# Repacking of the query and key parts into six slots, and a new order for the attention pipeline's shared-bank work, operand loads and phase boundaries

A Trainium2 kernel in raw Bass, reviewed for correctness before it was run.

## The reference

~~~python
import numpy as np
import jax
import jax.numpy as jnp
def _softmax(x, axis=-1):
    return jax.nn.softmax(x, axis=axis)
def _gelu(x):
    return jax.nn.gelu(x, approximate=True)
def _silu(x):
    return jax.nn.silu(x)
def _sigmoid(x):
    return jax.nn.sigmoid(x)
def _layernorm(x, axis=-1, eps=1e-05):
    m = jnp.mean(x, axis=axis, keepdims=True)
    v = jnp.var(x, axis=axis, keepdims=True)
    return (x - m) / jnp.sqrt(v + eps)
def _scatter_add(tgt, idx, src, axis=0):
    return tgt.at[idx].add(src)
def _segment_sum(src, seg, n):
    return jax.ops.segment_sum(src, seg, n)
kernel_name = 'mk_vit_tower_d1_tok_img1024_r4_cdf952'
def setup_inputs(seed: int=0):
    np.random.seed(seed)
    _w = jnp.asarray
    def _rec_inputs():
        import jax
        import jax.numpy as jnp
        _rk = jax.random.key(seed)
        x = jax.random.uniform(jax.random.fold_in(_rk, 1), (16, 3, 256, 256), jnp.float32, 0.0, 1)
        return x
    x = _rec_inputs()
    def _L0_tok_setup():
        import jax, jax.numpy as jnp
        import numpy as np
        _GRAY_W = (0.2989, 0.587, 0.114)
        key = jax.random.key(seed)
        x = jax.random.uniform(key, (32, 3, 256, 256), dtype=jnp.float32)
        sx = jnp.array([[-3.0, 0.0, 3.0], [-10.0, 0.0, 10.0], [-3.0, 0.0, 3.0]], dtype=jnp.float32)
        scharr = jnp.stack([sx, sx.T])[:, None, :, :]
        return {'x': x, 'scharr': scharr}
    _L0_tok_all = _L0_tok_setup()
    _L0_tok_in = {k: v for k, v in _L0_tok_all.items() if k in ('scharr',)}
    del _L0_tok_all
    def _L0_attn_setup():
        import math
        import jax, jax.numpy as jnp
        import numpy as np
        D_MODEL = 256
        N_HEADS = 16
        D_K = D_MODEL // N_HEADS
        D_C = 64
        B, S = (2, 512)
        key = jax.random.key(seed)
        ks = jax.random.split(key, 7)
        sd = lambda fan_in: 1.0 / math.sqrt(fan_in)
        return {'x': jax.random.normal(ks[0], (B, S, D_MODEL), dtype=jnp.float32), 'W_dq': jax.random.uniform(ks[1], (D_MODEL, D_C), minval=-sd(D_MODEL), maxval=sd(D_MODEL), dtype=jnp.float32), 'W_uq': jax.random.uniform(ks[2], (D_C, N_HEADS * D_K), minval=-sd(D_C), maxval=sd(D_C), dtype=jnp.float32), 'W_dkv': jax.random.uniform(ks[3], (D_MODEL, D_C), minval=-sd(D_MODEL), maxval=sd(D_MODEL), dtype=jnp.float32), 'W_uk': jax.random.uniform(ks[4], (D_C, N_HEADS * D_K), minval=-sd(D_C), maxval=sd(D_C), dtype=jnp.float32), 'W_uv': jax.random.uniform(ks[5], (D_C, N_HEADS * D_K), minval=-sd(D_C), maxval=sd(D_C), dtype=jnp.float32), 'W_o': jax.random.uniform(ks[6], (N_HEADS * D_K, D_MODEL), minval=-sd(N_HEADS * D_K), maxval=sd(N_HEADS * D_K), dtype=jnp.float32)}
    _L0_attn_all = _L0_attn_setup()
    _L0_attn_in = {k: v for k, v in _L0_attn_all.items() if k in ('W_dq', 'W_uq', 'W_dkv', 'W_uk', 'W_uv', 'W_o')}
    del _L0_attn_all
    def _L0_ffn_setup():
        import jax, jax.numpy as jnp
        import numpy as np
        key = jax.random.key(seed)
        kx, kw = jax.random.split(key)
        x = jax.random.normal(kx, (32, 1024, 256), dtype=jnp.float32)
        weight = jax.random.normal(kw, (256, 256), dtype=jnp.float32) * 0.01
        return {'x': x, 'weight': weight}
    _L0_ffn_all = _L0_ffn_setup()
    _L0_ffn_in = {k: v for k, v in _L0_ffn_all.items() if k in ('weight',)}
    del _L0_ffn_all
    return {'x': x, 'L0_tok_scharr': _L0_tok_in['scharr'], 'L0_attn_W_dq': _L0_attn_in['W_dq'], 'L0_attn_W_uq': _L0_attn_in['W_uq'], 'L0_attn_W_dkv': _L0_attn_in['W_dkv'], 'L0_attn_W_uk': _L0_attn_in['W_uk'], 'L0_attn_W_uv': _L0_attn_in['W_uv'], 'L0_attn_W_o': _L0_attn_in['W_o'], 'L0_ffn_weight': _L0_ffn_in['weight']}
def reference(x, L0_tok_scharr, L0_attn_W_dq, L0_attn_W_uq, L0_attn_W_dkv, L0_attn_W_uk, L0_attn_W_uv, L0_attn_W_o, L0_ffn_weight):
    import jax
    import jax.numpy as jnp
    def _L0_tok_ref(x, scharr):
        import jax, jax.numpy as jnp
        import numpy as np
        _GRAY_W = (0.2989, 0.587, 0.114)
        w = jnp.asarray(_GRAY_W, dtype=x.dtype)
        gray = jnp.einsum('bchw,c->bhw', x, w)[:, None]
        edges = jax.lax.conv_general_dilated(gray, scharr, window_strides=(1, 1), padding='SAME', dimension_numbers=('NCHW', 'OIHW', 'NCHW'))
        abs_edges = jnp.sqrt(jnp.square(edges))
        edge = abs_edges.sum(axis=1) / 2
        return edge
    def _L0_attn_ref(x, W_dq, W_uq, W_dkv, W_uk, W_uv, W_o):
        import math
        import jax, jax.numpy as jnp
        import numpy as np
        D_MODEL = 256
        N_HEADS = 16
        D_K = D_MODEL // N_HEADS
        D_C = 64
        B, S = (2, 512)
        Bx, Sx, _ = x.shape
        c_q = x @ W_dq
        Q = (c_q @ W_uq).reshape(Bx, Sx, N_HEADS, D_K)
        c_kv = x @ W_dkv
        K = (c_kv @ W_uk).reshape(Bx, Sx, N_HEADS, D_K)
        V = (c_kv @ W_uv).reshape(Bx, Sx, N_HEADS, D_K)
        scores = jnp.einsum('bqhd,bkhd->bhqk', Q, K) / math.sqrt(D_K)
        causal = jnp.tril(jnp.ones((Sx, Sx), dtype=bool))
        scores = jnp.where(causal, scores, -jnp.inf)
        attn = jax.nn.softmax(scores, axis=-1)
        out = jnp.einsum('bhqk,bkhd->bqhd', attn, V).reshape(Bx, Sx, N_HEADS * D_K)
        return out @ W_o
    def _L0_ffn_ref(x, weight):
        import jax, jax.numpy as jnp
        import numpy as np
        b_weight = jnp.sign(weight)
        return jnp.einsum('bsi,oi->bso', x, b_weight)
    h = _L0_tok_ref(x, L0_tok_scharr)
    h = h + _L0_attn_ref(_layernorm(h, axis=-1), L0_attn_W_dq, L0_attn_W_uq, L0_attn_W_dkv, L0_attn_W_uk, L0_attn_W_uv, L0_attn_W_o)
    h = h + _L0_ffn_ref(_layernorm(h, axis=-1), L0_ffn_weight)
    return h
_drawn_inputs = setup_inputs
def setup_inputs(seed=0):
    import zlib
    import numpy as np
    out = dict(_drawn_inputs(seed))
    spreads = {}
    factors = {'L0_attn_W_dq': 8.0, 'L0_attn_W_uq': 8.0, 'L0_attn_W_uk': 8.0}
    for name, (base, spread) in spreads.items():
        noise = np.random.default_rng([zlib.crc32(name.encode()), seed]).standard_normal(out[name].shape)
        drawn = base * np.exp(spread * noise) if base else spread * noise
        out[name] = jnp.asarray(drawn.astype(out[name].dtype))
    for name, factor in factors.items():
        out[name] = (out[name] * factor).astype(out[name].dtype)
    return out
~~~

## The kernel before

This version passed the check below.

Parts that the change does not touch are left out, as marked.

~~~python
import concourse.bass as bass
from concourse import mybir
from contextlib import ExitStack
F32 = mybir.dt.float32
BF16 = mybir.dt.bfloat16
ALU = mybir.AluOpType
ACT = mybir.ActivationFunctionType
AX = mybir.AxisListType
P = 128
IMAGES = 16
CH = 3
S = 256
D = 256
T = S // P
DC = 64
H = 16
DK = D // H
GRAY = (0.2989, 0.587, 0.114)
EPS = 1e-5
TAPS = 3
FILTERS = 2
RB = 32
NB = S // RB
RI = RB + TAPS - 1
KC = TAPS * RI
W2 = D + 2
PARTS = 3
SLOTS = 8
SLOTS_OF_PART = (slice(1, 5, 3), slice(2, 6, 3), slice(0, 8, 7))
COPIES = ((1, 3), (5, 6))
RUN = 3
KQ = 2 * RUN * DK
KM = KQ + PARTS
G = 4
NG = H // G
HALF = H // T
VW = 32
MASK = -3.0e38
SCALE = DK ** -0.5
def held(count):
    return max(count, 0) if isinstance(count, int) else count
class At:
    def __init__(self, j, u, off):
        self.n = 2 * j + (u + off)
        self.slot = (u + off) % 2
        self.turn = j + ((u + off) // 2 + 1)
        self.live = not isinstance(self.n, int) or 0 <= self.n < IMAGES
def steps(engine, step, ahead, behind, first=None, last=None):
    first = -ahead if first is None else first
    last = IMAGES - 1 + behind if last is None else last
    lo = (behind + 3) // 2 * 2
    hi = (IMAGES - ahead) // 2 * 2
    for k in range(first, lo):
        step(k // 2, k % 2)
    if last >= hi:
# ... lines 56 to 60 left out
def build(nc, x, scharr, w_dq, w_uq, w_dkv, w_uk, w_uv, w_o, w_ffn, out):
    gray_dram = nc.dram_tensor("gray_padded", [IMAGES, S + 2, W2], F32, kind="Internal").ap()
    parts_dram = nc.dram_tensor("qk_parts", [IMAGES, SLOTS, T, P, S], BF16, kind="Internal").ap()
    attn_dram = nc.dram_tensor("attn_scratch", [IMAGES, S, D], F32, kind="Internal").ap()
    with ExitStack() as ctx:
        def sb(name, shape, dt=F32):
            return ctx.enter_context(nc.sbuf_tensor(name, shape, dt))
        def sem(name):
            return ctx.enter_context(nc.semaphore(name))
# ... lines 70 to 83 left out
        bank = ctx.enter_context(nc.psum_tensor("bank", [P, 8, 512], F32))
# ... lines 85 to 185 left out
        v_done = sem("v_done")
        v_copied = sem("v_copied")
        part0_done = sem("part0_done")
        rest_done = sem("rest_done")
        part1_done = sem("part1_done")
        part2_done = sem("part2_done")
        copies_done = sem("copies_done")
        st_in = [[sem(f"st_in{s}{h}") for h in range(2)] for s in range(2)]
        v_ready = sem("v_ready")
        row_in = [sem(f"row_in{h}") for h in range(2)]
        hi_done = sem("hi_done")
        lo_done = sem("lo_done")
        max_hi_done = sem("max_hi_done")
        max_lo_done = sem("max_lo_done")
        k0_done = sem("k0_done")
        k1_done = sem("k1_done")
        capped = sem("capped")
        exp0_done = sem("exp0_done")
        exp1_done = sem("exp1_done")
        o_done = sem("o_done")
        o_copied = sem("o_copied")
        cut = [sem(f"cut{i}") for i in range(4)]
        mt_done = sem("mt_done")
        mt_copied = sem("mt_copied")
        ot_done = sem("ot_done")
        recip_done = sem("recip_done")
        attn_done = sem("attn_done")
        attn_out = sem("attn_out")
        a_in = [sem(f"a_in{s}") for s in range(2)]
# ... lines 215 to 231 left out
        def _(sp):
            def load_x(a):
                sp.dma_start(x_sb[:, a.slot, :, :, :],
                             x[bass.ds(a.n, 1)].rearrange("a c (t p) w -> p (a c) t w", p=P)
                             ).then_inc(x_in[a.slot], 16)
            def front(j, u):
                later, ahead, done = At(j, u, 4), At(j, u, 2), At(j, u, -3)
                if done.live:
                    sp.wait_ge(part2_done, done.n + 1)
                    sp.sem_inc(passed[0])
                    sp.wait_ge(copies_done, 2 * (done.n + 1))
                    sp.dma_start(parts_dram[bass.ds(done.n, 1)].rearrange("a c t p s -> p (a c t) s"),
                                 parts[:, done.slot, :, :, :].rearrange("p c t s -> p (c t) s")
                                 ).then_inc(parts_out[done.slot], 16)
                if ahead.live:
                    image = ahead.n * ((S + 2) * W2)
                    starts = [image + dx if isinstance(image, int) else sp.snap(image + dx)
                              for dx in range(TAPS)]
                    sp.wait_ge(gray_done, ahead.n + 1)
                    sp.sem_inc(passed[0])
                    sp.dma_start(gray_dram[bass.ds(ahead.n, 1), 1:S + 1, :]
                                 .rearrange("a (t p) w -> p (a t) w", p=P),
                                 gray[:, ahead.slot, :, :]).then_inc(gray_out[ahead.slot], 16)
                    if later.live:
                        load_x(later)
                    sp.wait_ge(filters_done, held(T * (ahead.n - 1)))
                    sp.sem_inc(passed[0])
                    sp.wait_ge(gray_out[ahead.slot], 16 * ahead.turn)
                    sp.sem_inc(passed[0])
                    if isinstance(ahead.n, int) and ahead.n < 2:
                        sp.wait_ge(edges_out, 32)
                        sp.wait_ge(padded, 3)
                    for dx in range(TAPS):
                        sp.dma_start(rows[dx * RI:(dx + 1) * RI, ahead.slot, :, :],
                                     bass.AP(gray_dram.tensor, starts[dx],
                                             [[W2, RI], [RB * W2, NB], [1, D]])
                                     ).then_inc(rows_in[ahead.slot], 16)
            block_of_slot = T * P * S
            def load_operands(a, hf):
                image = a.n * (SLOTS * block_of_slot)
                for st, run, first, stride in ((q_st, 0, 0, 1), (q_st, 1, 1, 1), (k_st, 0, 4, 0), (k_st, 1, 5, 1)):
                    start = image + (first * block_of_slot + hf * P * S)
                    start = start if isinstance(start, int) else sp.snap(start)
                    sp.dma_start(st[run * RUN * DK:(run + 1) * RUN * DK, a.slot, hf * HALF:(hf + 1) * HALF, :],
                                 bass.AP(parts_dram.tensor, start,
                                         [[stride * block_of_slot, RUN], [HALF * S, DK], [1, HALF * S]])
                                 ).then_inc(st_in[a.slot][hf], 16)
            def rows_of_max(a, hf):
                sp.wait_ge(mt_copied, 2 * a.n + hf + 1)
                sp.sem_inc(passed[0])
                sp.dma_start(q_st[KQ:KM, a.slot, hf * HALF:(hf + 1) * HALF, :],
                             max_rows[:, :]).then_inc(row_in[hf], 16)
            def attention(j, u):
                ahead, here, done, past = At(j, u, 1), At(j, u, 0), At(j, u, -1), At(j, u, -2)
                if done.live:
                    rows_of_max(done, 1)
                if ahead.live and not (isinstance(ahead.n, int) and ahead.n < 1):
                    sp.wait_ge(k1_done, held(NG * (ahead.n - 2) + 2))
                    sp.sem_inc(passed[0])
                    load_operands(ahead, 0)
                if here.live:
                    rows_of_max(here, 0)
                if past.live:
                    sp.wait_ge(attn_done, T * (past.n + 1))
                    sp.dma_start(attn_dram[bass.ds(past.n, 1)].rearrange("a (t p) d -> p (a t) d", p=P),
                                 attn[:, :, :]).then_inc(attn_out, 16)
                if ahead.live and not (isinstance(ahead.n, int) and ahead.n < 1):
                    sp.wait_ge(k1_done, held(NG * (ahead.n - 1)))
                    sp.sem_inc(passed[0])
                    load_operands(ahead, 1)
            def tail(j, u):
                ahead, done = At(j, u, 2), At(j, u, -1)
                if ahead.live:
                    sp.wait_ge(at_done, held(ahead.n - 1))
                    if isinstance(ahead.n, int):
                        sp.wait_ge(attn_out, 16 * IMAGES if ahead.n >= 2 else 16 * (ahead.n + 3))
                    sp.dma_start(a_sb[:, ahead.slot, :, :],
                                 attn_dram[bass.ds(ahead.n, 1)].rearrange("a (t p) d -> p (a t) d", p=P)
                                 ).then_inc(a_in[ahead.slot], 16)
                if done.live:
                    sp.wait_ge(z_done, done.n + 1)
                    sp.dma_start(out[bass.ds(done.n, 1)].rearrange("a (t p) d -> p (a t) d", p=P),
                                 z[:, done.slot, :, :]).then_inc(z_out[done.slot], 16)
            load_x(At(0, 0, 0))
            load_x(At(0, 1, 0))
            sp.wait_ge(padded, 1)
            for dx in range(TAPS):
                sp.dma_start(taps[dx * RI:(dx + 1) * RI, :, :].unsqueeze(3),
                             bass.AP(scharr.tensor, scharr.offset + dx,
                                     [[0, RI], [TAPS * TAPS, FILTERS], [TAPS, TAPS], [1, 1]]),
                             allow_slow_non_contiguous=True).then_inc(taps_in, 16)
# ... lines 323 to 326 left out
            sp.dma_start(raw_k[DC:2 * DC, :], w_uk).then_inc(up_in, 16)
            sp.dma_start(w_c[:, :, 0:DC], w_dq.rearrange("(t p) c -> p t c", p=P)).then_inc(weights_in, 16)
            sp.dma_start(w_c[:, :, DC:2 * DC], w_dkv.rearrange("(t p) c -> p t c", p=P)).then_inc(weights_in, 16)
            sp.dma_start(w_v[DC:2 * DC, :], w_uv).then_inc(weights_in, 16)
            sp.dma_start(raw_w, w_ffn.rearrange("(t p) i -> p t i", p=P)).then_inc(ffn_in, 16)
            sp.dma_start(w_out[:, :, :], w_o.rearrange("(t p) n -> p t n", p=P)).then_inc(weights_in, 16)
            steps(sp, front, 4, 3, first=-2, last=IMAGES)
            sp.wait_ge(parts_out[0], 16)
            load_operands(At(0, 0, 0), 0)
            load_operands(At(0, 0, 0), 1)
            for k in (IMAGES + 1, IMAGES + 2):
                front(k // 2, k % 2)
            for s in range(2):
                sp.wait_ge(parts_out[s], 16 * IMAGES // 2)
            steps(sp, attention, 1, 2, first=0)
            steps(sp, tail, 2, 1)
            sp.wait_ge(attn_out, 16 * IMAGES)
            for s in range(2):
                sp.wait_ge(z_out[s], 16 * IMAGES // 2)
        @block.gpsimd
        def _(pool):
            pool.memset(neg_max[:, :, :], 0.0).then_inc(padded, 1)
# ... lines 349 to 354 left out
            pool.memset(gray[:, :, :, W2 - 1:W2], 0.0).then_inc(bordered, 1)
            pool.memset(ident[:, :], 0.0).then_inc(cleared, 1)
            pool.memset(ident_bf[:, :], 0.0).then_inc(cleared, 1)
            pool.memset(mask_qk[:, :, :], 0.0).then_inc(cleared, 1)
            pool.memset(mask_kq[:, :, :], 0.0).then_inc(cleared, 1)
            pool.memset(cap_kq[:, :], -MASK).then_inc(cleared, 1)
            pool.wait_ge(zeroed, 1)
            for dx in range(TAPS):
                if dx:
                    pool.wait_ge(drawn, dx)
                pool.affine_select(out=diag, in_=diag, compare_op=ALU.not_equal, fill=1.0,
                                   base=-dx * RI, pattern=[[-1, TAPS], [-1, RB]],
                                   channel_multiplier=1).then_inc(drawn, 1)
            pool.wait_ge(cleared, 5)
            for m in (ident, ident_bf):
                pool.affine_select(out=m[:, :], in_=m[:, :], compare_op=ALU.not_equal, fill=1.0, base=0,
# ... lines 371 to 375 left out
            pool.affine_select(out=cap_kq[:, :], in_=cap_kq[:, :], compare_op=ALU.is_ge, fill=MASK,
                               base=0, pattern=[[1, P]], channel_multiplier=-1).then_inc(drawn, 1)
            def front(j, u):
                done = At(j, u, -2)
                if done.live:
                    pool.wait_ge(part1_done, done.n + 1)
                    pool.tensor_tensor(parts[:, done.slot, SLOTS_OF_PART[2], :, :], rest[:, :, :, :],
                                       parts[:, done.slot, SLOTS_OF_PART[1], :, :],
                                       ALU.subtract).then_inc(part2_done, 1)
            def cut_max(a, hf):
                k = 2 * a.n + hf + 1
                heads = slice(hf * HALF, (hf + 1) * HALF)
                pool.wait_ge(max_hi_done, NG * a.n + 2 * hf + 2)
                pool.wait_ge(max_lo_done, NG * a.n + 2 * hf + 2)
                pool.wait_ge(mt_done, held(k - 1))
                pool.sem_inc(passed[1])
# ... lines 392 to 399 left out
                pool.tensor_tensor(max_parts[:, :, 2, :], max_rest[:, :, :], max_parts[:, :, 1, :],
                                   ALU.subtract).then_inc(cut[3], 1)
            def attention(j, u):
                here, done = At(j, u, 0), At(j, u, -1)
                if done.live:
                    cut_max(done, 1)
                if here.live:
                    cut_max(here, 0)
                    pool.wait_ge(o_done, held(NG * (here.n - 1)))
                    pool.sem_inc(passed[1])
                    for t in range(T):
                        last = pool.tensor_copy(v_now[:, here.slot, t, :, 0:DK],
                                                v_all[:, bass.ds(here.n, 1), t, :]
                                                .rearrange("p a (h d) -> p (a h) d", d=DK))
                    last.then_inc(v_ready, 1)
            steps(pool, front, 0, 2)
            pool.wait_ge(band_ready, 1)
            pool.wait_ge(up_ready, 1)
            pool.wait_ge(edges_out, 32)
            pool.memset(v_now[:, :, :, :, DK:VW], 1.0).then_inc(ones_set, 1)
            pool.wait_ge(ones_set, 1)
            pool.memset(k_st[KQ:KM, :, :, :], 1.0).then_inc(ones_set, 1)
            pool.wait_ge(v_copied, IMAGES)
            pool.wait_ge(ones_set, 2)
            steps(pool, attention, 0, 1)
        @block.scalar
        def _(act):
            def front(j, u):
                ahead, here, done, past = At(j, u, 2), At(j, u, 0), At(j, u, -1), At(j, u, -2)
                if here.live:
# ... lines 430 to 436 left out
                if ahead.live:
                    act.wait_ge(x_in[ahead.slot], 16 * ahead.turn)
                    act.wait_ge(gray_out[ahead.slot], held(16 * (ahead.turn - 1)))
                    nc.scalar.activation(gray[:, ahead.slot, :, 1:D + 1], x_sb[:, ahead.slot, 0, :, :],
                                         ACT.Copy, scale=GRAY[0]).then_inc(red_done, 1)
# ... lines 442 to 444 left out
                if past.live:
                    act.wait_ge(qk_done, past.n + 1)
                    act.wait_ge(parts_out[past.slot], held(16 * (past.turn - 1)))
                    nc.scalar.copy(parts[:, past.slot, SLOTS_OF_PART[0], :, :], ps_qk[:, :, :, :]
                                   ).then_inc(part0_done, 1)
                if done.live:
# ... lines 451 to 453 left out
                if past.live:
                    act.wait_ge(v_done, past.n + 1)
                    nc.scalar.copy(v_all[:, bass.ds(past.n, 1), :, :].rearrange("p a t d -> p (a t) d"),
                                   ps_v).then_inc(v_copied, 1)
            def copy_max_rows(a, hf):
                act.wait_ge(mt_done, 2 * a.n + hf + 1)
                if hf:
                    act.wait_ge(row_in[0], 16 * (a.n + 1))
                else:
                    act.wait_ge(row_in[1], held(16 * a.n))
                nc.scalar.copy(max_rows[:, :], ps_mt[0:PARTS * HALF, 0:S]).then_inc(mt_copied, 1)
            def attention(j, u):
                here, done, past = At(j, u, 0), At(j, u, -1), At(j, u, -2)
                for g in range(NG):
                    at = NG * done.n + g
                    if g == 3 and here.live:
                        copy_max_rows(here, 0)
                    if done.live:
                        act.wait_ge(k0_done, at + 1)
                        act.wait_ge(o_done, held(at - NG + 1))
                        nc.scalar.activation(probs[:, g, :, 0:S], ps_k0, ACT.Exp,
                                             scale=SCALE).then_inc(exp0_done, 1)
                    if g == 0 and done.live:
                        copy_max_rows(done, 1)
                    if done.live:
                        act.wait_ge(capped, at + 1)
                        nc.scalar.activation(probs[:, g, :, S:S + P], ps_k1, ACT.Exp,
                                             scale=SCALE).then_inc(exp1_done, 1)
                    late = done if g >= 2 else past
                    if late.live:
                        lg = (g - 2) % NG
                        act.wait_ge(o_done, NG * late.n + lg + 1)
                        if lg == 0:
                            act.wait_ge(ot_done, held(T * (late.n - 1)))
                        nc.scalar.copy(o_un[:, late.slot, lg, :], ps_o).then_inc(o_copied, 1)
            def tail(j, u):
                ahead, here, done = At(j, u, 1), At(j, u, 0), At(j, u, -1)
                if done.live:
# ... lines 492 to 502 left out
            steps(act, front, 2, 2)
            act.wait_ge(gray_done, IMAGES)
            act.wait_ge(filters_done, T * IMAGES)
            steps(act, attention, 0, 2)
            act.wait_ge(sign_ready, 1)
            steps(act, tail, 1, 1)
        @block.vector
        def _(dve):
# ... lines 511 to 542 left out
            def front(j, u):
# ... lines 544 to 569 left out
                if here.live:
# ... lines 571 to 574 left out
                    for t in range(T):
                        nc.vector.tensor_scalar(xn[:, t, :], h_all[:, bass.ds(here.n, 1), t, :]
                                                .rearrange("p a d -> p (a d)"),
                                                mv[:, t, 0:1], rstd[:, t:t + 1],
                                                ALU.subtract, ALU.mult).then_inc(xn_done, 1)
                if past.live:
                    p0, p1 = (parts[:, past.slot, s, :, :] for s in SLOTS_OF_PART[:2])
                    dve.wait_ge(part0_done, past.n + 1)
                    dve.wait_ge(part2_done, held(past.n))
                    nc.vector.tensor_tensor(rest[:, :, :, :], ps_qk[:, :, :, :], p0,
                                            ALU.subtract).then_inc(rest_done, 1)
                    nc.vector.tensor_copy(parts[:, past.slot, COPIES[0][1], :, :],
                                          parts[:, past.slot, COPIES[0][0], :, :]).then_inc(copies_done, 1)
                    dve.wait_ge(rest_done, past.n + 1)
                    nc.vector.tensor_copy(p1, rest[:, :, :, :]).then_inc(part1_done, 1)
                    dve.wait_ge(part1_done, past.n + 1)
                    nc.vector.tensor_copy(parts[:, past.slot, COPIES[1][1], :, :],
                                          parts[:, past.slot, COPIES[1][0], :, :]).then_inc(copies_done, 1)
            def normalize(a, t):
                k = T * a.n + t + 1
                o = ps_m.rearrange("p (h d) -> p h d", d=VW)
                dve.wait_ge(ot_done, k)
                nc.vector.reciprocal(recip[:, t, :], o[:, :, DK]).then_inc(recip_done, 1)
                dve.wait_ge(recip_done, k)
                dve.wait_ge(attn_out, held(16 * a.n))
                nc.vector.tensor_tensor(attn[:, t, :].rearrange("p (h d) -> p h d", d=DK), o[:, :, 0:DK],
                                        recip[:, t, :].unsqueeze(2).to_broadcast([P, H, DK]),
                                        ALU.mult).then_inc(attn_done, 1)
            def attention(j, u):
                here, done, past = At(j, u, 0), At(j, u, -1), At(j, u, -2)
                for g in range(NG):
                    at = NG * here.n + g
                    heads = slice(g * G, (g + 1) * G)
                    if g == 3 and past.live:
                        normalize(past, 1)
                    if here.live:
                        if g % 2 == 0:
                            dve.wait_ge(cut[1], held(2 * here.n - 1 + g // 2))
                        dve.wait_ge(hi_done, at + 1)
                        nc.vector.tensor_reduce(neg_max[:, 1, heads], ps_hi, AX.X, ALU.max,
                                                negate=True).then_inc(max_hi_done, 1)
                    if g == 2 and past.live:
                        normalize(past, 0)
                    if here.live:
                        dve.wait_ge(lo_done, at + 1)
                        nc.vector.tensor_reduce(neg_max[:, 0, heads], ps_lo, AX.X, ALU.max,
                                                negate=True).then_inc(max_lo_done, 1)
                    if done.live:
                        dve.wait_ge(k1_done, NG * done.n + g + 1)
                        nc.vector.tensor_tensor(ps_k1, ps_k1,
                                                cap_kq[:, :].unsqueeze(1).to_broadcast([P, G, P]),
                                                ALU.min).then_inc(capped, 1)
            def tail(j, u):
                here, done = At(j, u, 0), At(j, u, -1)
                if here.live:
                    dve.wait_ge(proj_done, here.n + 1)
                    dve.wait_ge(z_done, held(here.n - 1))
                    nc.vector.tensor_tensor(y[:, here.slot, :, :], ps_y[here.slot],
                                            h_all[:, bass.ds(here.n, 1), :, :]
                                            .rearrange("p a t d -> p (a t) d"), ALU.add).then_inc(y_done, 1)
                    dve.wait_ge(y_done, here.n + 1)
                    dve.sem_inc(passed[2])
                    for t in range(T):
                        nc.vector.bn_stats(stats[:, t, :], y[:, here.slot, t, :]).then_inc(stats2_done, 1)
                    for t in range(T):
                        dve.wait_ge(stats2_done, T * here.n + t + 1)
                        dve.sem_inc(passed[2])
                        nc.vector.bn_aggr(mv[:, t, :], stats[:, t, :]).then_inc(mv2_done, 1)
                    dve.wait_ge(mv2_done, T * (here.n + 1))
# ... lines 644 to 652 left out
                if done.live:
                    dve.wait_ge(ffn_done, done.n + 1)
                    dve.wait_ge(z_out[done.slot], held(16 * (done.turn - 1)))
                    nc.vector.tensor_tensor(z[:, done.slot, :, :], ps_z[done.slot],
                                            y[:, done.slot, :, :], ALU.add).then_inc(z_done, 1)
# ... lines 658 to 668 left out
        def _(pe):
            def turn(dst, src, done):
                for c in range(T):
                    for t in range(T):
# ... lines 673 to 675 left out
            def filters(here, t):
# ... lines 677 to 681 left out
                last.then_inc(filters_done, 1)
            def front(j, u):
                here, done, past = At(j, u, 0), At(j, u, -1), At(j, u, -2)
                if here.live:
                    pe.wait_ge(rows_in[here.slot], 3 * 16 * here.turn)
                    for t in range(T):
                        pe.wait_ge(abs_done, held(T * (here.n - 1) + t + 1))
# ... lines 689 to 693 left out
                if past.live:
                    pe.wait_ge(c_copied, past.n + 1)
                    pe.wait_ge(rest_done, held(past.n))
                    for i, w in enumerate((w_q, w_k)):
                        for t in range(T):
                            last = nc.tensor.matmul(ps_qk[:, i, t, :],
                                                    w[:, t, :, :].rearrange("p d h -> p (d h)"),
                                                    c_t[:, past.slot, :], start=True, stop=True)
                    last.then_inc(qk_done, 1)
                if done.live:
                    pe.wait_ge(xt_copied, done.n + 1)
                    for c in range(T):
                        last = nc.tensor.matmul(ps_c, w_c[:, c, :], xn_t[:, c, :],
                                                start=(c == 0), stop=(c == T - 1))
                    last.then_inc(c_done, 1)
                if past.live:
                    pe.wait_ge(v_copied, held(past.n))
                    for t in range(T):
                        last = nc.tensor.matmul(ps_v[:, t, :], c_t[:, past.slot, t * P:(t + 1) * P], w_v[:, :],
                                                start=True, stop=True)
                    last.then_inc(v_done, 1)
            two = G // 2
            def hi_scores(a, g):
                at = NG * a.n + g
                q = q_st[0:KQ, a.slot, :, :]
                k = k_st[0:KQ, a.slot, :, :]
                if g % 2 == 0:
                    pe.wait_ge(st_in[a.slot][g // 2], 4 * 16 * a.turn)
                pe.wait_ge(max_hi_done, held(at))
                for b in range(2):
                    for i in range(two):
                        hh = g * G + b * two + i
                        nc.tensor.matmul(ps_hi[:, b * two + i, :], q[:, hh, P:S], k[:, hh, :],
                                         start=(i == 0), stop=False, skip_group_check=True)
                    last = nc.tensor.matmul(ps_hi[:, b * two:(b + 1) * two, P:S], ident_bf[:, :],
                                            mask_qk[:, 0:two, :], start=False, stop=True,
                                            skip_group_check=True)
                last.then_inc(hi_done, 1)
            def lo_scores(a, g):
                q = q_st[0:KQ, a.slot, :, :]
                k = k_st[0:KQ, a.slot, :, :]
                pe.wait_ge(max_lo_done, held(NG * a.n + g))
                for i in range(G):
                    hh = g * G + i
                    nc.tensor.matmul(ps_lo[:, i, :], q[:, hh, 0:P], k[:, hh, 0:P],
                                     start=(i == 0), stop=False, skip_group_check=True)
                nc.tensor.matmul(ps_lo[:, :, :], ident_bf[:, :], mask_qk[:, :, :], start=False, stop=True,
                                 skip_group_check=True).then_inc(lo_done, 1)
            def key_scores(a, g):
                at = NG * a.n + g
                q = q_st[0:KM, a.slot, :, :]
                k = k_st[0:KM, a.slot, :, :]
# ... lines 746 to 758 left out
                for i in range(G):
                    hh = g * G + i
                    last = nc.tensor.matmul(ps_k1[:, i, :], k[:, hh, P:S], q[:, hh, P:S],
                                            start=True, stop=True)
                last.then_inc(k1_done, 1)
            def values(a, g):
                at = NG * a.n + g
                if g == 0:
                    pe.wait_ge(v_ready, a.n + 1)
                pe.wait_ge(exp1_done, at + 1)
                pe.wait_ge(o_copied, held(at))
                for i in range(G):
                    nc.tensor.matmul(ps_o[i * VW:(i + 1) * VW, :], v_now[:, a.slot, 0, g * G + i, :],
                                     probs[:, g, i, 0:S], start=True, stop=False, skip_group_check=True)
                for i in range(G):
                    last = nc.tensor.matmul(ps_o[i * VW:(i + 1) * VW, P:S], v_now[:, a.slot, 1, g * G + i, :],
                                            probs[:, g, i, S:S + P], start=False, stop=True,
                                            skip_group_check=True)
                last.then_inc(o_done, 1)
            def turn_max(a, hf):
                pe.wait_ge(cut[3], 2 * a.n + hf + 1)
                pe.wait_ge(mt_copied, held(2 * a.n + hf))
                for t in range(T):
                    last = nc.tensor.transpose(ps_mt[0:PARTS * HALF, t * P:(t + 1) * P],
                                               max_parts[:, t, :, :].rearrange("p c h -> p (c h)"),
                                               ident_bf[:, :])
                last.then_inc(mt_done, 1)
            def turn_output(a, t):
                for g in range(NG):
                    last = nc.tensor.transpose(ps_m[:, g * P:(g + 1) * P],
                                               o_un[:, a.slot, g, t * P:(t + 1) * P], ident[:, :])
                last.then_inc(ot_done, 1)
            def attention(j, u):
                here, done, past = At(j, u, 0), At(j, u, -1), At(j, u, -2)
                for g in range(NG):
                    if here.live:
                        hi_scores(here, g)
                        if g == 3:
                            pe.wait_ge(attn_done, held(T * (here.n - 1)))
                            turn_max(here, 0)
                        lo_scores(here, g)
                    if g == 2 and past.live:
                        if done.live:
                            pe.wait_ge(mt_copied, 2 * (done.n + 1))
                        pe.wait_ge(attn_done, held(T * past.n))
                        pe.wait_ge(o_copied, NG * (past.n + 1))
                        turn_output(past, 0)
                    if done.live:
                        key_scores(done, g)
                    if g == 0 and done.live:
                        turn_max(done, 1)
                    late = done if g >= 2 else past
                    if late.live:
                        values(late, (g - 2) % NG)
                    if g == 2 and past.live:
                        pe.wait_ge(attn_done, T * past.n + 1)
                        turn_output(past, 1)
            def product(dst, src_t, w, done):
                for t in range(T):
                    for c in range(T):
                        last = nc.tensor.matmul(dst[:, t, :], src_t[:, c, t * P:(t + 1) * P], w[:, c, :],
                                                start=(c == 0), stop=(c == T - 1))
                last.then_inc(done, 1)
            def tail(j, u):
# ... lines 823 to 827 left out
                if done.live:
                    pe.wait_ge(yn_done, T * (done.n + 1))
                    pe.wait_ge(yt_copied, held(done.n - 1))
                    turn(ps_yt[done.slot], yn, yt_done)
                if ahead.live:
                    pe.wait_ge(a_in[ahead.slot], 16 * ahead.turn)
                    pe.wait_ge(at_copied, held(ahead.n - 1))
                    turn(ps_at[ahead.slot], a_sb[:, ahead.slot, :, :], at_done)
                if done.live:
                    pe.wait_ge(yt_copied, done.n + 1)
                    pe.wait_ge(z_done, held(done.n - 1))
                    product(ps_z[done.slot], yn_t, w_sign, ffn_done)
            pe.wait_ge(drawn, TAPS + 5)
            pe.wait_ge(band_ready, 1)
            pe.wait_ge(compared, 2)
            turn(ps_w, signs, turned)
            pe.wait_ge(up_ready, 1)
            pe.wait_ge(weights_in, 4 * 16)
            steps(pe, front, 0, 2)
            pe.wait_ge(xt_copied, IMAGES)
            pe.wait_ge(abs_done, T * IMAGES)
            pe.wait_ge(c_copied, IMAGES)
            pe.wait_ge(ones_set, 2)
            pe.wait_ge(rest_done, IMAGES)
            pe.wait_ge(v_copied, IMAGES)
            pe.wait_ge(sign_ready, 1)
            steps(pe, attention, 0, 2)
            pe.wait_ge(max_lo_done, NG * IMAGES)
            pe.wait_ge(exp1_done, NG * IMAGES)
            pe.wait_ge(o_copied, NG * IMAGES)
            pe.wait_ge(attn_done, T * IMAGES)
            steps(pe, tail, 1, 1)
_INS = ['x', 'L0_tok_scharr', 'L0_attn_W_dq', 'L0_attn_W_uq', 'L0_attn_W_dkv', 'L0_attn_W_uk',
        'L0_attn_W_uv', 'L0_attn_W_o', 'L0_ffn_weight']
def kernel(**inputs):
    import numpy as _np
    import concourse.bacc as _bacc
# ... lines 865 to 868 left out
    for name in _INS:
        a = _np.ascontiguousarray(inputs[name])
        arrays[f"in_{name}"] = a
        args.append(nc.dram_tensor(f"in_{name}", a.shape, _mybir.dt.from_np(a.dtype), kind="ExternalInput").ap())
    out = nc.dram_tensor("out_dram", (IMAGES, S, D), F32, kind="ExternalOutput").ap()
# ... lines 874 to 877 left out
~~~

## The change

The change stores each bf16 part of Q and K once, in six slots, and builds the six partial products with paired DMA reads, so the two Vector copies and their semaphore go away. In attention, the transposes of the row maxima and of the output, and the two normalisations, move to other points of the trip so that engines wait less on each other. The first operand load, the ones rows of `k_st` and the first tail loads start earlier. Some waits on `attn_done` and `ones_set` are narrowed or moved to the places judged to need them.

~~~diff
--- before.py
+++ after.py
@@ -24,13 +24,14 @@
 RI = RB + TAPS - 1
 KC = TAPS * RI
 W2 = D + 2
 PARTS = 3
-SLOTS = 8
-SLOTS_OF_PART = (slice(1, 5, 3), slice(2, 6, 3), slice(0, 8, 7))
-COPIES = ((1, 3), (5, 6))
-RUN = 3
-KQ = 2 * RUN * DK
+SLOTS = 2 * PARTS
+SLOTS_OF_PART = (slice(0, 5, 4), slice(1, 6, 4), slice(2, 4))
+PRODUCTS = 6
+FROM_Q = ((0, 0), (1, 0), (0, 2))
+FROM_K = ((4, 1), (4, 1), (3, 1))
+KQ = PRODUCTS * DK
 KM = KQ + PARTS
 G = 4
 NG = H // G
 HALF = H // T
@@ -188,9 +189,8 @@
         part0_done = sem("part0_done")
         rest_done = sem("rest_done")
         part1_done = sem("part1_done")
         part2_done = sem("part2_done")
-        copies_done = sem("copies_done")
         st_in = [[sem(f"st_in{s}{h}") for h in range(2)] for s in range(2)]
         v_ready = sem("v_ready")
         row_in = [sem(f"row_in{h}") for h in range(2)]
         hi_done = sem("hi_done")
@@ -238,9 +238,8 @@
                 later, ahead, done = At(j, u, 4), At(j, u, 2), At(j, u, -3)
                 if done.live:
                     sp.wait_ge(part2_done, done.n + 1)
                     sp.sem_inc(passed[0])
-                    sp.wait_ge(copies_done, 2 * (done.n + 1))
                     sp.dma_start(parts_dram[bass.ds(done.n, 1)].rearrange("a c t p s -> p (a c t) s"),
                                  parts[:, done.slot, :, :, :].rearrange("p c t s -> p (c t) s")
                                  ).then_inc(parts_out[done.slot], 16)
                 if ahead.live:
@@ -268,15 +267,16 @@
                                      ).then_inc(rows_in[ahead.slot], 16)
             block_of_slot = T * P * S
             def load_operands(a, hf):
                 image = a.n * (SLOTS * block_of_slot)
-                for st, run, first, stride in ((q_st, 0, 0, 1), (q_st, 1, 1, 1), (k_st, 0, 4, 0), (k_st, 1, 5, 1)):
-                    start = image + (first * block_of_slot + hf * P * S)
-                    start = start if isinstance(start, int) else sp.snap(start)
-                    sp.dma_start(st[run * RUN * DK:(run + 1) * RUN * DK, a.slot, hf * HALF:(hf + 1) * HALF, :],
-                                 bass.AP(parts_dram.tensor, start,
-                                         [[stride * block_of_slot, RUN], [HALF * S, DK], [1, HALF * S]])
-                                 ).then_inc(st_in[a.slot][hf], 16)
+                for st, pairs in ((q_st, FROM_Q), (k_st, FROM_K)):
+                    for i, (first, stride) in enumerate(pairs):
+                        start = image + (first * block_of_slot + hf * P * S)
+                        start = start if isinstance(start, int) else sp.snap(start)
+                        sp.dma_start(st[i * 2 * DK:(i + 1) * 2 * DK, a.slot, hf * HALF:(hf + 1) * HALF, :],
+                                     bass.AP(parts_dram.tensor, start,
+                                             [[stride * block_of_slot, 2], [HALF * S, DK], [1, HALF * S]])
+                                     ).then_inc(st_in[a.slot][hf], 16)
             def rows_of_max(a, hf):
                 sp.wait_ge(mt_copied, 2 * a.n + hf + 1)
                 sp.sem_inc(passed[0])
                 sp.dma_start(q_st[KQ:KM, a.slot, hf * HALF:(hf + 1) * HALF, :],
@@ -290,16 +290,16 @@
                     sp.sem_inc(passed[0])
                     load_operands(ahead, 0)
                 if here.live:
                     rows_of_max(here, 0)
+                if ahead.live and not (isinstance(ahead.n, int) and ahead.n < 1):
+                    sp.wait_ge(k1_done, held(NG * (ahead.n - 1)))
+                    sp.sem_inc(passed[0])
+                    load_operands(ahead, 1)
                 if past.live:
                     sp.wait_ge(attn_done, T * (past.n + 1))
                     sp.dma_start(attn_dram[bass.ds(past.n, 1)].rearrange("a (t p) d -> p (a t) d", p=P),
                                  attn[:, :, :]).then_inc(attn_out, 16)
-                if ahead.live and not (isinstance(ahead.n, int) and ahead.n < 1):
-                    sp.wait_ge(k1_done, held(NG * (ahead.n - 1)))
-                    sp.sem_inc(passed[0])
-                    load_operands(ahead, 1)
             def tail(j, u):
                 ahead, done = At(j, u, 2), At(j, u, -1)
                 if ahead.live:
                     sp.wait_ge(at_done, held(ahead.n - 1))
@@ -311,8 +311,9 @@
                 if done.live:
                     sp.wait_ge(z_done, done.n + 1)
                     sp.dma_start(out[bass.ds(done.n, 1)].rearrange("a (t p) d -> p (a t) d", p=P),
                                  z[:, done.slot, :, :]).then_inc(z_out[done.slot], 16)
+            LAST_X = IMAGES - 4
             load_x(At(0, 0, 0))
             load_x(At(0, 1, 0))
             sp.wait_ge(padded, 1)
             for dx in range(TAPS):
@@ -329,18 +330,21 @@
             sp.dma_start(w_c[:, :, DC:2 * DC], w_dkv.rearrange("(t p) c -> p t c", p=P)).then_inc(weights_in, 16)
             sp.dma_start(w_v[DC:2 * DC, :], w_uv).then_inc(weights_in, 16)
             sp.dma_start(raw_w, w_ffn.rearrange("(t p) i -> p t i", p=P)).then_inc(ffn_in, 16)
             sp.dma_start(w_out[:, :, :], w_o.rearrange("(t p) n -> p t n", p=P)).then_inc(weights_in, 16)
-            steps(sp, front, 4, 3, first=-2, last=IMAGES)
+            steps(sp, front, 4, 3, first=-2, last=LAST_X)
             sp.wait_ge(parts_out[0], 16)
             load_operands(At(0, 0, 0), 0)
             load_operands(At(0, 0, 0), 1)
-            for k in (IMAGES + 1, IMAGES + 2):
+            for k in range(LAST_X + 1, IMAGES + 3):
                 front(k // 2, k % 2)
             for s in range(2):
                 sp.wait_ge(parts_out[s], 16 * IMAGES // 2)
-            steps(sp, attention, 1, 2, first=0)
-            steps(sp, tail, 2, 1)
+            steps(sp, attention, 1, 2, first=0, last=IMAGES)
+            for k in (-2, -1):
+                tail(k // 2, k % 2)
+            attention((IMAGES + 1) // 2, (IMAGES + 1) % 2)
+            steps(sp, tail, 2, 1, first=0)
             sp.wait_ge(attn_out, 16 * IMAGES)
             for s in range(2):
                 sp.wait_ge(z_out[s], 16 * IMAGES // 2)
         @block.gpsimd
@@ -357,8 +361,11 @@
             pool.memset(ident_bf[:, :], 0.0).then_inc(cleared, 1)
             pool.memset(mask_qk[:, :, :], 0.0).then_inc(cleared, 1)
             pool.memset(mask_kq[:, :, :], 0.0).then_inc(cleared, 1)
             pool.memset(cap_kq[:, :], -MASK).then_inc(cleared, 1)
+            pool.wait_ge(cleared, 5)
+            pool.memset(k_st[KQ:KM, :, :, :], 1.0).then_inc(ones_set, 1)
+            pool.wait_ge(ones_set, 1)
             pool.wait_ge(zeroed, 1)
             for dx in range(TAPS):
                 if dx:
                     pool.wait_ge(drawn, dx)
@@ -416,10 +423,8 @@
             pool.wait_ge(band_ready, 1)
             pool.wait_ge(up_ready, 1)
             pool.wait_ge(edges_out, 32)
             pool.memset(v_now[:, :, :, :, DK:VW], 1.0).then_inc(ones_set, 1)
-            pool.wait_ge(ones_set, 1)
-            pool.memset(k_st[KQ:KM, :, :, :], 1.0).then_inc(ones_set, 1)
             pool.wait_ge(v_copied, IMAGES)
             pool.wait_ge(ones_set, 2)
             steps(pool, attention, 0, 1)
         @block.scalar
@@ -465,17 +470,17 @@
             def attention(j, u):
                 here, done, past = At(j, u, 0), At(j, u, -1), At(j, u, -2)
                 for g in range(NG):
                     at = NG * done.n + g
-                    if g == 3 and here.live:
-                        copy_max_rows(here, 0)
                     if done.live:
                         act.wait_ge(k0_done, at + 1)
                         act.wait_ge(o_done, held(at - NG + 1))
                         nc.scalar.activation(probs[:, g, :, 0:S], ps_k0, ACT.Exp,
                                              scale=SCALE).then_inc(exp0_done, 1)
                     if g == 0 and done.live:
                         copy_max_rows(done, 1)
+                    if g == 2 and here.live:
+                        copy_max_rows(here, 0)
                     if done.live:
                         act.wait_ge(capped, at + 1)
                         nc.scalar.activation(probs[:, g, :, S:S + P], ps_k1, ACT.Exp,
                                              scale=SCALE).then_inc(exp1_done, 1)
@@ -582,15 +587,10 @@
                     dve.wait_ge(part0_done, past.n + 1)
                     dve.wait_ge(part2_done, held(past.n))
                     nc.vector.tensor_tensor(rest[:, :, :, :], ps_qk[:, :, :, :], p0,
                                             ALU.subtract).then_inc(rest_done, 1)
-                    nc.vector.tensor_copy(parts[:, past.slot, COPIES[0][1], :, :],
-                                          parts[:, past.slot, COPIES[0][0], :, :]).then_inc(copies_done, 1)
                     dve.wait_ge(rest_done, past.n + 1)
                     nc.vector.tensor_copy(p1, rest[:, :, :, :]).then_inc(part1_done, 1)
-                    dve.wait_ge(part1_done, past.n + 1)
-                    nc.vector.tensor_copy(parts[:, past.slot, COPIES[1][1], :, :],
-                                          parts[:, past.slot, COPIES[1][0], :, :]).then_inc(copies_done, 1)
             def normalize(a, t):
                 k = T * a.n + t + 1
                 o = ps_m.rearrange("p (h d) -> p h d", d=VW)
                 dve.wait_ge(ot_done, k)
@@ -605,17 +605,15 @@
                 for g in range(NG):
                     at = NG * here.n + g
                     heads = slice(g * G, (g + 1) * G)
                     if g == 3 and past.live:
-                        normalize(past, 1)
+                        normalize(past, 0)
                     if here.live:
                         if g % 2 == 0:
                             dve.wait_ge(cut[1], held(2 * here.n - 1 + g // 2))
                         dve.wait_ge(hi_done, at + 1)
                         nc.vector.tensor_reduce(neg_max[:, 1, heads], ps_hi, AX.X, ALU.max,
                                                 negate=True).then_inc(max_hi_done, 1)
-                    if g == 2 and past.live:
-                        normalize(past, 0)
                     if here.live:
                         dve.wait_ge(lo_done, at + 1)
                         nc.vector.tensor_reduce(neg_max[:, 0, heads], ps_lo, AX.X, ALU.max,
                                                 negate=True).then_inc(max_lo_done, 1)
@@ -623,8 +621,10 @@
                         dve.wait_ge(k1_done, NG * done.n + g + 1)
                         nc.vector.tensor_tensor(ps_k1, ps_k1,
                                                 cap_kq[:, :].unsqueeze(1).to_broadcast([P, G, P]),
                                                 ALU.min).then_inc(capped, 1)
+                    if g == 3 and past.live:
+                        normalize(past, 1)
             def tail(j, u):
                 here, done = At(j, u, 0), At(j, u, -1)
                 if here.live:
                     dve.wait_ge(proj_done, here.n + 1)
@@ -717,9 +717,9 @@
                 at = NG * a.n + g
                 q = q_st[0:KQ, a.slot, :, :]
                 k = k_st[0:KQ, a.slot, :, :]
                 if g % 2 == 0:
-                    pe.wait_ge(st_in[a.slot][g // 2], 4 * 16 * a.turn)
+                    pe.wait_ge(st_in[a.slot][g // 2], PRODUCTS * 16 * a.turn)
                 pe.wait_ge(max_hi_done, held(at))
                 for b in range(2):
                     for i in range(two):
                         hh = g * G + b * two + i
@@ -792,28 +792,26 @@
                 here, done, past = At(j, u, 0), At(j, u, -1), At(j, u, -2)
                 for g in range(NG):
                     if here.live:
                         hi_scores(here, g)
-                        if g == 3:
-                            pe.wait_ge(attn_done, held(T * (here.n - 1)))
-                            turn_max(here, 0)
                         lo_scores(here, g)
-                    if g == 2 and past.live:
-                        if done.live:
-                            pe.wait_ge(mt_copied, 2 * (done.n + 1))
-                        pe.wait_ge(attn_done, held(T * past.n))
-                        pe.wait_ge(o_copied, NG * (past.n + 1))
-                        turn_output(past, 0)
                     if done.live:
                         key_scores(done, g)
                     if g == 0 and done.live:
+                        pe.wait_ge(attn_done, held(T * (done.n - 1)))
                         turn_max(done, 1)
+                    if g == 2 and here.live:
+                        turn_max(here, 0)
+                    if g == 3 and past.live:
+                        pe.wait_ge(attn_done, T * past.n + 1)
+                        turn_output(past, 1)
                     late = done if g >= 2 else past
                     if late.live:
                         values(late, (g - 2) % NG)
                     if g == 2 and past.live:
-                        pe.wait_ge(attn_done, T * past.n + 1)
-                        turn_output(past, 1)
+                        pe.wait_ge(mt_copied, 2 * (past.n + 2) + 1 if here.live else 2 * IMAGES)
+                        pe.wait_ge(o_copied, NG * (past.n + 1))
+                        turn_output(past, 0)
             def product(dst, src_t, w, done):
                 for t in range(T):
                     for c in range(T):
                         last = nc.tensor.matmul(dst[:, t, :], src_t[:, c, t * P:(t + 1) * P], w[:, c, :],
@@ -835,8 +833,10 @@
                     turn(ps_at[ahead.slot], a_sb[:, ahead.slot, :, :], at_done)
                 if done.live:
                     pe.wait_ge(yt_copied, done.n + 1)
                     pe.wait_ge(z_done, held(done.n - 1))
+                    if isinstance(done.n, int) and done.n == 0:
+                        pe.wait_ge(attn_done, T * IMAGES)
                     product(ps_z[done.slot], yn_t, w_sign, ffn_done)
             pe.wait_ge(drawn, TAPS + 5)
             pe.wait_ge(band_ready, 1)
             pe.wait_ge(compared, 2)
@@ -846,17 +846,16 @@
             steps(pe, front, 0, 2)
             pe.wait_ge(xt_copied, IMAGES)
             pe.wait_ge(abs_done, T * IMAGES)
             pe.wait_ge(c_copied, IMAGES)
-            pe.wait_ge(ones_set, 2)
+            pe.wait_ge(ones_set, 1)
             pe.wait_ge(rest_done, IMAGES)
             pe.wait_ge(v_copied, IMAGES)
             pe.wait_ge(sign_ready, 1)
             steps(pe, attention, 0, 2)
             pe.wait_ge(max_lo_done, NG * IMAGES)
             pe.wait_ge(exp1_done, NG * IMAGES)
             pe.wait_ge(o_copied, NG * IMAGES)
-            pe.wait_ge(attn_done, T * IMAGES)
             steps(pe, tail, 1, 1)
 _INS = ['x', 'L0_tok_scharr', 'L0_attn_W_dq', 'L0_attn_W_uq', 'L0_attn_W_dkv', 'L0_attn_W_uk',
         'L0_attn_W_uv', 'L0_attn_W_o', 'L0_ffn_weight']
 def kernel(**inputs):
~~~

## The check

The check is the build for the chip, then a run in the instruction-level simulator with its race detector on. The run must end, and the outputs must be finite and agree with the reference within bounds. The ways it can end:

A. it passes
B. a data race: two accesses to the same memory (SBUF, PSUM or DRAM) that nothing orders, a PSUM bank conflict among them
C. a semaphore race: a wait that different increments can meet, or an increment or clear that is not ordered with a wait and can change what the wait sees
D. deadlock or hang: instructions wait on each other for ever, whether the build finds the cycle, the simulator stops, or the run times out
E. NaN or inf turns up in an output or on the way
F. wrong values: finite, but they differ from the reference by more than the check allows
G. a read of memory that was never written or still holds another tile's data, or an access out of bounds
H. the build refuses the kernel: no space, an operand or instruction that the hardware rules do not allow, or a check of the builder such as low-precision accumulation
I. the chip stops the program with an error

## The review, before the run

**Slots and products.** `SLOTS_OF_PART` gives q0,k0 = 0,4; q1,k1 = 1,5; q2,k2 = 2,3. `FROM_Q` reads 0,0 / 1,1 / 0,2 and `FROM_K` reads 4,5 / 4,5 / 3,4. The products are q0k0, q0k1, q1k0, q1k1, q0k2, q2k0, the same six as before. Each DMA moves 32×8×256 = 2·16·2048 elements. KQ stays 96. Safe.

**`st_in`.** Six DMAs per half give 96 per turn, and the wait is `PRODUCTS * 16 * a.turn`. Safe.

**`parts` without `copies_done`.** `part2_done` follows `part1_done`, then `rest_done`, then `part0_done`, so the store sees all six slots. Reuse is held by `parts_out`. Safe.

**`ones_set`.** The `k_st` memset now comes first, and Pool waits for it before the `v_now` memset, so PE's wait for 1 has one meaning. `values` reaches the `v_now` ones through `v_ready`. Safe, unless `k_st` shares bytes with a setup buffer in lines not shown.

**SP order.** `LAST_X` = 12 equals `hi` = 12 in `steps`, so the loop still runs, and steps 13 to 18 follow. `load_operands(ahead, 1)` keeps its `k1_done` wait. `tail(-2)` and `tail(-1)` need `attn_out` at 48 and 64, already issued. Step 17 stores image 15 before any wait for 256. No cycle found.

**Trip order across engines.** PE's `turn_max(here, 0)` at g=2 needs maxima from g=0,1. ACT copies the rows after exp0 of g=2. PE's wait for `mt_copied` 2n+1 then frees `turn_output(past, 0)`, and DVE normalises at g=3. No deadlock found.

**`ps_m`, the least trusted place.** PE writes it in `turn_output`, and DVE reads it in `normalize`. The old waits suggest that `ps_mt` shares its bank.

The old code guarded `turn_output(past, 0)` with `pe.wait_ge(attn_done, held(T * past.n))`. That line is gone. Its replacement is `pe.wait_ge(attn_done, held(T * (done.n - 1)))`, the same number, but it sits under `if g == 0 and done.live`.

For trips up to 16 this covers the write. PE's attention runs to trip 17, however, because `steps(pe, attention, 0, 2)` ends at IMAGES − 1 + 2. There `done.n` = 16 is not live and `past.n` = 15 is.

- Trip 16, g=3: PE waits `attn_done` ≥ 29 and runs `turn_output(14, 1)`. DVE runs `normalize(14, 1)` after its last `capped`, raising `attn_done` to 30.
- Trip 17, g=0,1: PE runs only `values(15, 2)` and `values(15, 3)`, with waits on `exp1_done` and `o_copied`.
- Trip 17, g=2: PE waits `mt_copied` ≥ 32 and `o_copied` ≥ 64, then `turn_output(15, 0)` overwrites `ps_m`.
- The next wait on `attn_done` (≥ 31) comes only at g=3, after that write.

No indirect path closes the gap. `o_copied` 64 leads through `exp1_done` back to `capped` for image 15, g=3. DVE issues that before `normalize(14, 1)`, which now stands at the end of the g=3 body. `mt_copied` 32 is older still. SP waits for `attn_done` 30, but PE waits on nothing SP does afterwards in trip 17. The write after read on `ps_m` is therefore unordered, and it is a same-bank PE/DVE pair as well. The Trainium skill's PSUM page says such an overlap is not arbitrated and must be guarded by semaphores.

In time, DVE will probably finish first, since PE still has three `values` calls and their copies to get through. Values would then look right, and only an ordering check reports it.

**Tail.** PE's wait for all `attn_done` moved to the first `ps_z` product. `ps_at` and `ps_y` come earlier and must avoid `ps_m`'s bank; that map is not shown.

**Numerics.** The terms are the same, summed in another order.

Chances: A 0.14, B 0.75, C 0.03, D 0.03, E 0.005, F 0.02, G 0.01, H 0.01, I 0.005.
Forecast: B.

## The result

The version failed with a data race.

~~~text
PsumBankConflict: PSUM bank conflict (core 0): PE WRITE(bank) and the earlier DVE READ(bank) both use PSUM bank 7, partitions 0-31, and nothing orders them: the earlier instruction is DVE instruction #491 and engine PE is only synchronized with DVE instructions through #489. Two engines may not access one 2048-byte PSUM bank within the same 32-partition quadrant at the same time, reads included and whether or not their bytes overlap (here partitions 0-127 on DVE and 0-127 on PE): the bank is one single-ported RAM per partition and the hardware does not arbitrate. On trn2 the NEFF runs to completion and NRT reports TRAINIUM_NC_ERROR_TYPE_PSUM_COLLISION (NRT_EXEC_COMPLETED_WITH_ERR, code 1004), a colliding read can return corrupted data and a colliding Activation or DVE write is mostly dropped; measured for every pairing of a PE write, an Activation read or write and a DVE read or write in one block, clean across quadrants and across banks. Order the two with a semaphore wait, or put them on different banks. (neuron-cc's scheduler fences such pairs, in a pass concourse does not run; Tile serializes the accesses to each PSUM bank.)
Prior Instruction I-2231 : DVE TensorTensor wait:S[attn_out]>=224 out=[dt.float32@attn_set+256:[[512, 128], [1, 256]]] in=[dt.float32@bank_set+3584:[[4096, 128], [32, 16], [1, 16]], dt.float32@recip_set+16:[[32, 128], [1, 16], [0, 16]]] op=AluOpType.mult  update:S[attn_done]++1
Current Instruction I-3764 :  PE Matmult wait:S[o_copied]>=64 out=[dt.float32@bank_set+3584:[[4096, 128], [1, 128]]] in=[dt.float32@ident_set:[[128, 128], [1, 128]], dt.float32@shared_set+7168:[[8192, 128], [1, 128]]] start_tensor_calc=True stop_tensor_calc=True is_transpose=True tile_size=(128, 128) tile_position=(0, 0) 
~~~

## The repair

A later version passed the same check. Against the failing version:

~~~diff
--- before.py
+++ after.py
@@ -803,18 +803,19 @@
                         turn_max(here, 0)
                     if g == 3 and past.live:
                         pe.wait_ge(attn_done, T * past.n + 1)
                         turn_output(past, 1)
                     late = done if g >= 2 else past
                     if late.live:
                         values(late, (g - 2) % NG)
                     if g == 2 and past.live:
                         pe.wait_ge(mt_copied, 2 * (past.n + 2) + 1 if here.live else 2 * IMAGES)
+                        pe.wait_ge(attn_done, held(T * past.n))
                         pe.wait_ge(o_copied, NG * (past.n + 1))
                         turn_output(past, 0)
             def product(dst, src_t, w, done):
                 for t in range(T):
                     for c in range(T):
                         last = nc.tensor.matmul(dst[:, t, :], src_t[:, c, t * P:(t + 1) * P], w[:, c, :],
                                                 start=(c == 0), stop=(c == T - 1))
                 last.then_inc(done, 1)
             def tail(j, u):
~~~

## Why

**The fault.** `ps_m` lies in PSUM bank 7. PE fills it in `turn_output` and DVE empties it in `normalize`, twice per image. Before PE refills the bank for a new image, both `normalize` calls of the image before must have finished.

The old code stated this at the write itself: `pe.wait_ge(attn_done, held(T * past.n))`, ahead of `turn_output(past, 0)` in the same `if` block. The change deleted that line. The same bound now appears as `pe.wait_ge(attn_done, held(T * (done.n - 1)))`. Since `done.n - 1` equals `past.n`, the number is the same, but the wait stands under `if g == 0 and done.live`.

`steps(pe, attention, 0, 2)` runs trips 0 to 17. In trips 2 to 16 both images are live, so the moved wait covers the write. In trip 17 `done.n` is 16 and not live, while `past.n` is 15 and live. The wait is skipped and the write is not.

**Order of events.**
- Trip 16, g = 3, PE: `turn_output(14, 1)`, after a wait for `attn_done` ≥ 29, then `values(15, 1)`.
- Trip 16, g = 3, DVE: the last `capped` operation (image 15), then `normalize(14, 1)`, which the change moved behind it. It brings `attn_done` to 30.
- Trip 17, g = 0 and 1, PE: `values(15, 2)` and `values(15, 3)`.
- Trip 17, g = 2, PE: waits for `mt_copied` ≥ 32 and `o_copied` ≥ 64, then `turn_output(15, 0)`.

Both waits PE makes there lead back to DVE work that precedes `normalize(14, 1)`. `o_copied` 64 passes through `exp1_done` 64 to `capped` 64, and `mt_copied` 32 is older. PE's next `attn_done` wait, for 31, comes at g = 3, after the write.

**The tool's message matches.** The DVE instruction waits for `attn_out` ≥ 224 = 16 · 14 and writes `attn_set+256`, which is t = 1; this is the multiply of `normalize(14, 1)`. It reads `bank_set+3584`, and 3584 = 7 · 512. The PE instruction is a transpose that waits for `o_copied` ≥ 64 = 4 · 16 and writes from the same offset; this is the first transpose of `turn_output(15, 0)`. PE is ordered after DVE only through #489, and the multiply is #491.

**The repair.** The one added line puts `pe.wait_ge(attn_done, held(T * past.n))` back in front of `turn_output(past, 0)`. In trip 17 it waits for 30, which only the completion of `normalize(14, 1)` reaches. In trips 2 to 16 it repeats a bound already met at g = 0.

It is a real ordering on the reader's completion, so it cures the fault rather than hiding it. It adds no cycle: `normalize(14, 1)` needs `ot_done` 30 and `attn_out` 224, the `capped` operation ahead of it needs `k1_done` 64, and none of these depends on later PE work. The repair contains nothing else. The six-slot layout, the paired loads, the early `k_st` memset, the SP order and the moved tail wait stayed as they were and passed.

**Not settled.** The message does not name #489; that it belongs to the last `capped` operation is the likely reading. Nothing shows whether the two instructions overlapped in simulated time, or whether the outputs would have been wrong. The bank of `ps_mt` is not shown.

## On a chip

It can do harm if the two overlap: the Trainium skill's PSUM page says the hardware does not arbitrate between engines on one bank and quadrant, so the run can end with `PSUM_COLLISION` (status 1004) and DVE could read wrong data. Here the bytes overlap too, so PE could overwrite columns of image 14 that DVE has not yet read. Whether they would meet in time is not shown; after `turn_output(14, 1)` PE must first run `values(15, 1)` to `values(15, 3)` and wait for their copies.

## The review in hindsight

The forecast was right in letter, place and trip. The deciding step was to compare the deleted wait with its replacement by guard as well as by number: "the same number, but it sits under `if g == 0 and done.live`". The review then ran the pipeline to its last trip, where "`done.n` = 16 is not live and `past.n` = 15 is".

It also closed the indirect paths before concluding. It followed `o_copied` back to `capped` and saw that `normalize(14, 1)` "now stands at the end of the g=3 body", behind that point. The tool's two instructions, with waits of 224 and 64, are the pair it named.

The remark that DVE would probably finish first was a guess about timing, and the run neither confirms nor refutes it. No step of the argument for the race rests on it.

## What to carry to other kernels

When a wait moves to another place in a software pipeline, compare the condition it now sits under with the condition of the access it protects, not only the count it waits for. Walk the drain trips one by one: there the newer image is no longer live while the older one still writes. When a reader is also moved later in its engine's program, check again how far each remaining semaphore chain reaches, because a chain that ends at the instruction before the reader orders nothing after it. For PSUM, do this per bank and quadrant for each pair of engines.
